# A change to a kernel

A Trainium2 kernel in raw Bass. Each change is traced through the code before it is run; then its result is given, and at the end why.

## The inputs

From the reference program:

~~~python
kernel_name = 'mk_gps_d1_gnn_r16_05cc9f'
~~~

The reference program's inputs, by name, type and shape:

~~~text
x: float32 [625, 1024]
src: int32 [20625]
dst: int32 [20625]
L0_gnn_W: float32 [1024, 1024]
L0_gnn_a: float32 [1, 2048]
L0_mix_w_qkv: float32 [3072, 1024]
L0_mix_w_out: float32 [1024, 1024]
L0_mix_b_out: float32 [1024]
L0_ffn_router_w: float32 [8, 1024]
L0_ffn_rg: float32 [8, 1024, 4096]
L0_ffn_ru: float32 [8, 1024, 4096]
L0_ffn_rd: float32 [8, 4096, 1024]
L0_ffn_sg: float32 [1024, 8192]
L0_ffn_su: float32 [1024, 8192]
L0_ffn_sd: float32 [8192, 1024]
~~~

## The kernel

This version passes the check below. Parts that the changes do not touch are left out, as marked.

~~~python
from contextlib import ExitStack
import numpy as np
import concourse.bass as bass
from concourse import mybir
F32 = mybir.dt.float32
F32R = mybir.dt.float32r
BF16 = mybir.dt.bfloat16
F16 = mybir.dt.float16
I32 = mybir.dt.int32
U32 = mybir.dt.uint32
ALU = mybir.AluOpType
ACT = mybir.ActivationFunctionType
AXX = mybir.AxisListType.X
P = 128
N = 625
TP = 125
NT = N // TP
D = 1024
KT = D // P
HALF = 512
E = 8
CAP = int(1.25 * N / E)
IR = 4 * D
IS = 8 * D
NE = 20625
EC = NE // TP
EG = 28
NG = 6
ECP = EG * NG
DIGIT = 4096.0
SC = (N + 1) // 2
# ... lines 32 to 35 left out
PAIRS = HEADS // 2
EPS = 1e-5
RMS_EPS = float(np.finfo(np.float32).eps)
FMAX = float(np.finfo(np.float32).max)
# ... lines 40 to 45 stand in the diff
STEPS = E * Q
# ... lines 47 to 53 stand in the diff
G_K, G_V, G_Q, G_OUT = 4, 8, 12, 16
ACT_CHUNKS = (3, 5, 7, 9, 12, 14, 16, 18, 21, 23, 25, 27)
SLOTS = 7
DVE_ONEHOTS = 2 * EG - len(ACT_CHUNKS)
# ... lines 58 to 61 left out
AGG_BANK = (7, 0, 1, 2)
V_BANK = (3, 4, 1, 2, 0)
KV_BANK = (3, 4, 1)
Q_PARTS = ((0, 1), (2,), (3,), ())
# ... lines 66 to 74 stand in the diff
        self.last_unit = [max(u for u in range(U) if self.source(u)[0] == b) for b in range(BLK)]
    def shared(self, u):
        return self.s <= u < self.s + 4
    def source(self, u):
        def rows(half):
            return lambda t: t[:, half * 1024:(half + 1) * 1024]
        def columns(j):
            return lambda t: t[:].rearrange("p (k n) -> p k n", k=KT)[:, :, j * P:(j + 1) * P]
        if self.shared(u):
            return (self.s + (u - self.s) % 2 * 2) // 2, columns((u - self.s) // 2)
        return u // 2, rows(u % 2)
    def view(self, t, u):
# ... lines 87 to 94 stand in the diff
    def sem(name):
        if name not in sems:
            sems[name] = ctx.enter_context(nc.semaphore(name))
        return sems[name]
# ... lines 99 to 108 left out
    resid = place("resid", [TP, NT, D], F32)
# ... lines 110 to 123 left out
    c_hi = [place(f"c_hi{s}", [P, 1024], F32R) for s in range(RING)]
    c_lo = [place(f"c_lo{s}", [P, 1024], F32R) for s in range(RING)]
    xgT_hi = place("xgT_hi", [P, KT * CAP], F32R)
    xgT_lo = place("xgT_lo", [P, KT * CAP], F32R)
    sh_hi = place("sh_hi", [P, 2, NP2], F32R)
    sh_lo = place("sh_lo", [P, 2, NP2], F32R)
    s_silu = [place(f"s_silu{i}", [P, 314], F32) for i in range(2)]
    s_h = [place(f"s_h{i}", [P, 314], F32) for i in range(2)]
    r_silu = place("r_silu", [CAP, HALF], F32)
    r_h_at = here()
    r_h = [place(f"r_h{i}", [CAP, HALF], F32) for i in range(2)]
    hT_hi = place("hT_hi", [P, 8 * CAP], F32R)
    hT_lo = place("hT_lo", [P, 8 * CAP], F32R)
    eout = place("eout", [CAP, D], F32)
    out_at = here()
    eout_st = place("eout_st", [CAP, D], F32)
    xg = place("xg", [CAP, D], F32, at=out_at)
# ... lines 141 to 143 left out
    C = place("C", [TP, NT, SC, 2], F32)
    a_at = here()
    a_bc = place("a_bc", [TP, 2 * D], F32)
# ... lines 147 to 149 left out
    fm = [place(f"fm{i}", [P, HALF], F32) for i in range(2)]
    fe = [place(f"fe{i}", [P, HALF], F32) for i in range(2)]
    assert here() <= a_at + 2 * D * 4
    wl = [place(f"wl{i}", [P, 4 * D], F32, at=shared_at + i * 16384) for i in range(2)]
# ... lines 154 to 158 left out
    rw_in = place("rw_in", [E, D], F32)
    b_bc = place("b_bc", [TP, D], F32, at=rw_at)
# ... lines 161 to 179 left out
    sq = place("sq", [TP, D], F32, at=h_at + 2 * 4 * D)
# ... lines 181 to 198 left out
    rr = {n: place("rr_" + n, [TP, 8], F32) for n in
# ... lines 200 to 206 left out
    oh_d = [place(f"oh_d{i}", [TP, 640], BF16) for i in range(SLOTS)]
    oh_s = [place(f"oh_s{i}", [TP, 320], BF16) for i in range(SLOTS)]
# ... lines 209 to 224 left out
    S = place("S", [TP, NT, E, CAP], BF16, at=conv_at + 4 * 4096)
# ... lines 226 to 240 left out
    PS = [ctx.enter_context(nc.psum_tensor(f"ps{b}", [P, HALF], F32)) for b in range(8)]
# ... lines 242 to 259 left out
    YT0 = OUT0 + 2 * NT + 4 * 2
# ... lines 261 to 267 left out
        t, half = divmod(j, 2)
# ... lines 269 to 278 left out
    def _(sp):
# ... lines 280 to 294 left out
        def step(e, q, order=STEP):
# ... lines 296 to 300 left out
            for b, v in enumerate(blocks):
                if b >= RAW:
                    sp.wait_ge(sem("lo_done"), count(e, q, U, U + order.last_unit[b - RAW] + 1))
                else:
                    sp.wait_ge(sem("lo_done"), count(e, q, U, STEP.last_unit[b - RAW + BLK] + 1))
# ... lines 306 to 312 left out
        for t in range(NT):
            sp.wait_ge(sem("sd_added"), count(E - 1, Q - 1, 2 * NT, 2 * t + 2 + ONE))
# ... lines 315 to 317 left out
    def _(pool):
        chain = [0]
        def link(ins):
            chain[0] += 1
            ins.then_inc(sem("pool_chain"), 1)
            pool.wait_ge(sem("pool_chain"), chain[0])
# ... lines 324 to 332 left out
        link(nc.gpsimd.affine_select(out=ident[:], in_=ones[:], pattern=[[-1, P]], compare_op=ALU.is_equal,
                                     fill=0.0, base=0, channel_multiplier=1))
        link(nc.gpsimd.memset(ones_b[:], 1.0))
        link(nc.gpsimd.affine_select(out=tri[:], in_=ones_b[:], pattern=[[1, P]], compare_op=ALU.is_gt,
                                     fill=0.0, base=0, channel_multiplier=-1))
# ... lines 338 to 349 left out
        with pool.Fori(0, NG) as gr:
            pool.wait_ge(sem("digits"), gr * 2 + 2)
            nc.gpsimd.tensor_tensor(Ci[:, :, :, 0], Ci[:, :, :, 0], v_lo[:], ALU.add).then_inc(sem("counted"), 1)
            nc.gpsimd.tensor_tensor(Ci[:, :, :, 1], Ci[:, :, :, 1], v_int[:], ALU.add).then_inc(sem("counted"), 1)
# ... lines 354 to 357 left out
        for t in range(NT):
            nc.gpsimd.tensor_tensor(resid[:, t, :], resid[:, t, :], b_bc[:], ALU.add).then_inc(sem("biased"), 1)
# ... lines 360 to 399 left out
    def _(act):
        def count_group(gr, extra):
            for i, c in enumerate(ACT_CHUNKS):
                col = gr * EG + c
                if c >= SLOTS:
                    act.wait_ge(sem("onehot_used"), gr * (EG - 1) + (c - SLOTS + 1))
# ... lines 406 to 416 left out
            for dt in range(NT):
                act.wait_ge(sem("count_done"), gr * NT + dt + 1)
                if dt == 0:
                    act.wait_ge(sem("counted"), gr * 2 + 2)
                nc.scalar.copy(v_int[:, dt, :], PS[dt][0:TP, 0:SC]).then_inc(sem("count_out"), 1)
# ... lines 422 to 429 left out
        def std(tile):
            def f():
                act.wait_ge(sem("var_done"), tile)
                nc.scalar.activation(rstd[:, 0:1], mv[:, 0, 1:2], ACT.Sqrt).then_inc(sem("std_done"), 1)
# ... lines 434 to 436 left out
            nc.scalar.copy(part[0], part[2]).then_inc(sem("turned_hi"), 1)
# ... lines 438 to 456 left out
        for half in range(2):
            for t in range(NT):
                act.wait_ge(sem("proj"), proj_n(2 * half + 1, t))
                nc.scalar.copy(h[:, t, half * HALF:(half + 1) * HALF], PS[t][0:TP, :]).then_inc(sem("h_out"), 1)
# ... lines 461 to 466 left out
        for t in range(NT):
            feature_exp(t, TP, HALF)
# ... lines 469 to 475 left out
        for t in range(NT):
            feature_exp(NT + t, TP, HALF)
            if t < 4:
                w_part(G_V, t)
        for j in range(2 * NT):
            feature_exp(2 * NT + j, TP, HALF)
        for half in range(2):
# ... lines 483 to 490 left out
        for n in range(2 * PAIRS):
            g, i = divmod(n, 4)
# ... lines 493 to 505 left out
                w_part(g, i)
        for t in range(NT):
            act.wait_ge(sem("var_done"), NT + t + 1)
# ... lines 509 to 522 stand in the diff
            nc.scalar.copy(lgT[:, o:o + w], PS[hf][0:2 * E, 0:w]).then_inc(sem("lgT_out"), 1)
        def softmax_exp():
            act.wait_ge(sem("lg_done"), 1)
            nc.scalar.activation(rt["pr"][:], rt["lg"][:], ACT.Exp).then_inc(sem("pr_done"), 1)
        def step(e, q, order=STEP, routing=False):
            def hi(u):
                r, part = order.source(u)
                act.wait_ge(sem(f"raw_in{r % RAW}"), count(e, q, 16 * BLK // RAW, 16 * (r // RAW + 1)))
                act.wait_ge(sem("unit_used"), count(e, q, U, u + 1 - RING + USED0))
                nc.scalar.copy(order.view(c_hi[u % RING], u), part(raw[r % RAW])).then_inc(sem("hi_done"), 1)
            def silu_routed(b):
                act.wait_ge(sem("unit_used"), count(e, q, U, order.a_end[b] + USED0))
                act.wait_ge(sem("h_done"), count(e, q, 2, b + ONE))
                nc.scalar.activation(r_silu[:], PS[order.a_bank[b]][0:CAP, :], ACT.Silu).then_inc(sem("silu_done"), 1)
            def silu_shared(n):
                if n % 2 == 0:
                    act.wait_ge(sem("s_half"), count(e, q, 2, n // 2 + 1))
                else:
# ... lines 541 to 547 stand in the diff
                nc.scalar.copy(hT_hi[:, b * 4 * CAP:(b + 1) * 4 * CAP],
                               PS[T_BANK[b]][:, 0:4 * CAP]).then_inc(sem("thi_done"), 1)
            def tokens_hi(half):
                act.wait_ge(sem("xgT_ps"), e * 2 + (half + 1))
                nc.scalar.copy(xgT_hi[:, half * 4 * CAP:(half + 1) * 4 * CAP],
                               PS[A0 + half][:, 0:4 * CAP]).then_inc(sem("xg_hi"), 1)
            if order is LAST:
                for u in range(18):
                    hi(u)
                silu_routed(0)
# ... lines 558 to 569 stand in the diff
                return
# ... lines 571 to 577 stand in the diff
                hi(3)
            else:
                for u in range(10):
                    hi(u)
            silu_shared(0)
            silu_shared(1)
            if routing:
                act.wait_ge(sem("tok_ps"), 1)
                for u in range(4, 10):
                    hi(u)
# ... lines 588 to 591 left out
            hi(10)
            hi(11)
# ... lines 594 to 596 left out
            for u in range(12, 22):
                hi(u)
            silu_routed(0)
            for u in range(22, 28):
                hi(u)
            turned_hi(0)
            silu_routed(1)
            hi(28)
            hi(29)
# ... lines 606 to 611 left out
        for q in range(Q):
            step(E - 1, q, LAST if q == Q - 1 else STEP)
    @block.vector
    def _(dve):
        chain = [0]
        def link(ins):
            chain[0] += 1
            ins.then_inc(sem("dve_chain"), 1)
            dve.wait_ge(sem("dve_chain"), chain[0])
        V = nc.vector
# ... lines 622 to 629 left out
        link(V.tensor_scalar(dig_f[:], dig_f[:], DIGIT - 1.0, 1.0, ALU.mult, ALU.add))
        V.tensor_scalar(src_n[:], src_f[:], -1.0, None, ALU.mult).then_inc(sem("idx"), 1)
        V.tensor_scalar(dig_n[:], dig_f[:], -1.0, None, ALU.mult).then_inc(sem("indices"), 1)
# ... lines 633 to 645 left out
        def count_group(gr, first, between):
            for c in range(EG):
                col = gr * EG + c
                if c >= SLOTS:
                    dve.wait_ge(sem("onehot_used"), gr * (EG - 1) + (c - SLOTS + 1))
                elif not first and c < SLOTS - 1:
                    dve.wait_ge(sem("onehot_used"), gr * (EG - 1) + (c - SLOTS + 2))
                elif not first:
                    dve.wait_ge(sem("count_done"), gr * NT)
                V.tensor_scalar(oh_d[c % SLOTS][:, 0:626], iota_h[:, 0:626], dst_f[:, bass.ds(col, 1)], None,
                                ALU.is_equal).then_inc(sem("onehot"), 1)
                if c not in ACT_CHUNKS:
                    V.tensor_scalar(oh_s[c % SLOTS][:, 0:314], iota_h[:, 0:314], src_f[:, bass.ds(col, 1)],
                                    dig_f[:, bass.ds(col, 1)], ALU.is_equal, ALU.mult).then_inc(sem("onehot"), 1)
                if c in between:
                    between[c]()
        def first_layernorm(gr):
            def stats():
                for half in range(2):
                    V.bn_stats(st6[:, 0, half, :],
                               xf[:, bass.ds((gr - 1) * D + half * HALF, HALF)]).then_inc(sem("ln"), 1)
# ... lines 667 to 670 left out
                V.tensor_scalar(mv[:, 0, 1:2], mv[:, 0, 1:2], EPS, None, ALU.add).then_inc(sem("var_done"), 1)
            def apply():
                dve.wait_ge(sem("std_done"), gr)
                V.reciprocal(rstd[:, 0:1], rstd[:, 0:1]).then_inc(sem("ln"), 1)
                dve.wait_ge(sem("ln"), gr * 4)
                V.tensor_scalar(xnf[:, bass.ds((gr - 1) * D, D)], xf[:, bass.ds((gr - 1) * D, D)], mv[:, 0, 0:1],
                                rstd[:, 0:1], ALU.subtract, ALU.mult).then_inc(sem("xn_done"), 1)
# ... lines 678 to 685 left out
        def split_lo(n, part):
            dve.wait_ge(sem("turned_hi"), n + 1)
            V.tensor_tensor(part[1], part[2], part[0].bitcast(F32), ALU.subtract).then_inc(sem("turned_lo"), 1)
# ... lines 689 to 701 left out
        for t in range(NT):
# ... lines 703 to 706 left out
            V.tensor_scalar(diag[:, t, :], ident[0:TP, 0:TP], al[:, t, 0:1], None,
                            ALU.mult).then_inc(sem("diag_done"), 1)
# ... lines 709 to 718 left out
        def feature_map(n, ps, parts, cols, dest):
            dve.wait_ge(sem("fe_done"), n + 1)
            V.scalar_tensor_tensor(out=dest, in0=ps, scalar=0.0, in1=fe[n % 2][0:parts, 0:cols], op0=ALU.max,
                                   op1=ALU.add).then_inc(sem("fe_used"), 1)
        def k_map(half, t, g, between=None):
# ... lines 724 to 742 left out
        def edge_weights(dt):
            dve.wait_ge(sem("ez_done"), dt + 1)
            V.scalar_tensor_tensor(out=Cf[:, dt, 0:N], in0=zt[dt % 2][:], scalar=FMAX, in1=Ci[:, dt, 0:N],
                                   op0=ALU.min, op1=ALU.mult).then_inc(sem("ez_used"), 1)
        for dt in range(NT):
# ... lines 748 to 751 left out
            V.scalar_tensor_tensor(out=zt[dt % 2][:], in0=zt[dt % 2][:], scalar=SLOPE, in1=zt[dt % 2][:],
                                   op0=ALU.mult, op1=ALU.max).then_inc(sem("z_done"), 1)
# ... lines 754 to 764 left out
        for j in range(2 * NT):
# ... lines 766 to 771 left out
            V.tensor_scalar(gscr[j % 2][:], ps, rinv[:, t:t + 1], 0.0, ALU.mult, ALU.max).then_inc(sem("agg_used"), 1)
            dve.wait_ge(sem("agg_used"), j + 1)
            V.tensor_tensor(r, r, gscr[j % 2][:], ALU.add).then_inc(sem("agg_out"), 1)
            dve.wait_ge(sem("agg_out"), j + 1)
            dve.wait_ge(sem("fe_done"), nf + 1)
            V.scalar_tensor_tensor(out=r, in0=fe[nf % 2][0:TP, :], scalar=-1.0, in1=r, op0=ALU.add,
                                   op1=ALU.add).then_inc(sem("fe_used"), 1)
# ... lines 779 to 783 left out
        for b, (j0, cnt) in enumerate(TRIPLES):
            dve.wait_ge(sem("KV_ps"), b + 1)
            ps = PS[KV_BANK[b]][:, 0:cnt * VW].rearrange("p (j c) -> p j c", j=cnt)
            for i in range(2):
                o = slice(i * HD, (i + 1) * HD)
                V.tensor_copy(KV[o, j0:j0 + cnt, o], ps[o, :, o]).then_inc(sem("KV_out"), 1)
                V.tensor_copy(KV[o, j0:j0 + cnt, P + i:P + i + 1], ps[o, :, P:P + 1]).then_inc(sem("KV_out"), 1)
        for n in range(2 * PAIRS):
            j, hf = divmod(n, 2)
            o, w = HALVES[hf]
# ... lines 794 to 803 left out
        for t in range(NT + 1):
            if t < NT:
# ... lines 806 to 808 left out
                for ps, (j0, cnt) in zip(banks, TRIPLES):
                    V.tensor_scalar(dn[:, j0:j0 + cnt, :], ps[:, :, P:VW], 1e-6, None, ALU.add).then_inc(sem("dn"), 1)
                dve.wait_ge(sem("dn"), 3 * (t + 1))
                link(V.reciprocal(dr[:], dn[:]))
                if t >= 2:
                    dve.wait_ge(sem("turned"), OUT0 + 2 * (t - 1))
                for ps, (j0, cnt) in zip(banks, TRIPLES):
                    ins = V.tensor_tensor(
                        att[t % 2][:, j0 * P:(j0 + cnt) * P].rearrange("p (j two m) -> p j two m", j=cnt, two=2),
                        ps[:, :, 0:P].rearrange("p j (two m) -> p j two m", two=2),
                        dr[:, j0:j0 + cnt, :].unsqueeze(3).to_broadcast([TP, cnt, 2, HD]), ALU.mult)
# ... lines 820 to 823 left out
        def residual_add(half, t):
            dve.wait_ge(sem("proj"), proj_n(G_OUT + 2 * half + 1, t))
            r = resid[:, t, half * HALF:(half + 1) * HALF]
            V.tensor_tensor(r, PS[t][0:TP, :], r, ALU.add).then_inc(sem("o_out"), 1)
            dve.wait_ge(sem("o_out"), half * NT + t + 1)
            link(V.bn_stats(st6[:, t, half, :], r))
        def normalize(t):
            dve.wait_ge(sem("std_done"), NT + t + 1)
            link(V.reciprocal(rstd[:, t:t + 1], rstd[:, t:t + 1]))
            V.tensor_scalar(y[:, t, :], resid[:, t, :], mv[:, t, 0:1], rstd[:, t:t + 1], ALU.subtract,
                            ALU.mult).then_inc(sem("y_done"), 1)
# ... lines 835 to 842 left out
        for t in range(NT):
            residual_add(1, t)
            link(V.bn_aggr(mv[:, t, :], st6[:, t, :, :]))
            V.tensor_scalar(mv[:, t, 1:2], mv[:, t, 1:2], EPS, None, ALU.add).then_inc(sem("var_done"), 1)
# ... lines 847 to 849 left out
        for j in range(2 * NT):
            split_lo(YT0 + j, tokens_part(yT_hi, yT_lo, YT0 + j, j))
        T = rt
# ... lines 853 to 863 stand in the diff
            link(V.tensor_copy(T["lg"][:], lgs[:, :, 0, :]))
            link(V.tensor_tensor(T["lg"][:], T["lg"][:], lgs[:, :, 1, :], ALU.add))
            link(V.tensor_tensor(T["lg"][:], T["lg"][:], wide(rr["r"]), ALU.mult))
            link(V.tensor_reduce(rr["mx"][:, 0:NT], T["lg"][:], AXX, ALU.max))
            V.tensor_tensor(T["lg"][:], T["lg"][:], wide(rr["mx"]), ALU.subtract).then_inc(sem("lg_done"), 1)
            dve.wait_ge(sem("pr_done"), 1)
            link(V.tensor_reduce(rr["sum"][:, 0:NT], T["pr"][:], AXX, ALU.add))
            link(V.reciprocal(rr["sum"][:, 0:NT], rr["sum"][:, 0:NT]))
            link(V.tensor_tensor(T["pr"][:], T["pr"][:], wide(rr["sum"]), ALU.mult))
# ... lines 873 to 883 left out
            V.tensor_tensor(mask[:], T["oh1"][:], T["oh2"][:], ALU.add).then_inc(sem("mask_done"), 1)
            link(V.tensor_tensor(rr["den"][:, 0:NT], T["v8"][:, :, 0], T["v8"][:, :, 1], ALU.add))
            link(V.reciprocal(rr["den"][:, 0:NT], rr["den"][:, 0:NT]))
        def slots():
# ... lines 888 to 890 left out
            link(V.tensor_scalar(T["t1"][:], T["rank"][:], 1.0, None, ALU.add))
            link(V.tensor_tensor(T["t1"][:], T["t1"][:], mask[:], ALU.mult))
# ... lines 893 to 896 left out
        def slot_tokens():
            dve.wait_ge(sem("tok_ps"), 1)
            link(V.tensor_copy(slot_tok[:], PS[TOK_BANK][0:CAP, 0:2 * E].rearrange("p (e two) -> p e two", two=2)[:, :, 0]))
            link(V.scalar_tensor_tensor(out=slot_tok[:], in0=PS[TOK_BANK][0:CAP, 0:2 * E].rearrange("p (e two) -> p e two", two=2)[:, :, 1],
                                        scalar=float(TP), in1=slot_tok[:], op0=ALU.mult, op1=ALU.add))
            V.tensor_copy(tok_u[:], slot_tok[:]).then_inc(sem("tok_done"), 1)
        def choice_rows():
# ... lines 904 to 906 left out
            link(V.tensor_tensor(T["slot"][:], T["slot"][:], iotaslot[:].unsqueeze(1).to_broadcast(bc), ALU.add))
            for c, (oh, kv_, ps_) in enumerate((("oh1", "k1", "p1"), ("oh2", "k2", "p2"))):
                link(V.tensor_tensor(T["t1"][:], T[oh][:], T["keep"][:], ALU.mult))
                link(V.tensor_reduce(rr[kv_][:, 0:NT], T["t1"][:], AXX, ALU.add))
                link(V.tensor_tensor(T["t2"][:], T[oh][:], T["slot"][:], ALU.mult))
                link(V.tensor_reduce(rr[ps_][:, 0:NT], T["t2"][:], AXX, ALU.add))
                link(V.tensor_copy(pos_u[:, c, 0:NT], rr[ps_][:, 0:NT]))
                link(V.tensor_tensor(rr[kv_][:, 0:NT], rr[kv_][:, 0:NT], rr["den"][:, 0:NT], ALU.mult))
                link(V.tensor_tensor(wts[:, c, 0:NT], rr[kv_][:, 0:NT], T["v8"][:, :, c], ALU.mult))
        V.memset(PS[R0][0:CAP, :], 0.0).then_inc(sem("rd_clear"), 1)
        V.memset(PS[R0 + 1][0:CAP, :], 0.0).then_inc(sem("rd_clear"), 1)
        dve.wait_ge(sem("rd_clear"), 2)
        def routed_add(used, cleared):
            dve.wait_ge(sem("unit_used"), used)
            dve.wait_ge(sem("eout_clear"), cleared)
            for half in range(2):
                r = eout[:, half * HALF:(half + 1) * HALF]
                V.tensor_tensor(r, PS[R0 + half][0:CAP, :], r, ALU.add).then_inc(sem("rd_added"), 1)
        def choices_add(t0, t1):
            for t in range(t0, t1):
                for c in range(2):
                    dve.wait_ge(sem(f"g_in{c}_{t}"), 16)
                    link(V.scalar_tensor_tensor(out=resid[:, t, :], in0=got[c][t][:], scalar=wts[:, c, t:t + 1],
                                                in1=resid[:, t, :], op0=ALU.mult, op1=ALU.add))
        def step(e, q, order=STEP, routing=False):
            def lo(u):
                r, part = order.source(u)
                dve.wait_ge(sem("hi_done"), count(e, q, U, u + 1))
                V.tensor_tensor(order.view(c_lo[u % RING], u), part(raw[r % RAW]),
                                order.view(c_hi[u % RING], u).bitcast(F32), ALU.subtract).then_inc(sem("lo_done"), 1)
            def routed_inner(b):
                dve.wait_ge(sem("silu_done"), count(e, q, 6, order.silu_r + b + 1))
                V.tensor_tensor(r_h[b][:], PS[order.a_bank[b] + 1][0:CAP, :], r_silu[:], ALU.mult).then_inc(sem("h_done"), 1)
            def shared_inner(n):
# ... lines 941 to 947 stand in the diff
                dve.wait_ge(sem("sh_hi_done"), count(e, q, 4, n + 1))
                V.tensor_tensor(sh_lo[:, j, o:o + w], s_h[hf][:, 0:w], sh_hi[:, j, o:o + w].bitcast(F32),
                                ALU.subtract).then_inc(sem("sh_ready"), 1)
            def turned_lo(b):
                s = slice(b * 4 * CAP, (b + 1) * 4 * CAP)
# ... lines 953 to 955 left out
            def tokens_lo(half):
                s = slice(half * 4 * CAP, (half + 1) * 4 * CAP)
                dve.wait_ge(sem("xg_hi"), e * 2 + (half + 1))
                V.tensor_tensor(xgT_lo[:, s], PS[A0 + half][:, 0:4 * CAP], xgT_hi[:, s].bitcast(F32),
                                ALU.subtract).then_inc(sem("xgT_ready"), 1)
            def shared_add(n):
                t, half = divmod(n, 2)
                r = resid[:, t, half * HALF:(half + 1) * HALF]
                dve.wait_ge(sem("sd_done"), count(e, q, 2 * NT, n + 1))
                V.tensor_tensor(r, PS[X0 + n % 4][0:TP, :], r, ALU.add).then_inc(sem("sd_added"), 1)
            cleared = e + (1 if q == 0 else 2)
            if order is LAST:
# ... lines 968 to 985 stand in the diff
                shared_inner(1)
                choices_add(0, 2)
                shared_inner(2)
# ... lines 989 to 992 left out
                        choices_add(n // 2 + 1, n // 2 + 2)
                    shared_add(n)
                return
# ... lines 996 to 1001 stand in the diff
                slots()
                shared_inner(0)
                slot_tokens()
# ... lines 1005 to 1007 left out
                for u in range(4, 10):
                    lo(u)
                shared_inner(2)
            else:
                for u in range(10):
                    lo(u)
# ... lines 1014 to 1019 left out
            lo(10)
            lo(11)
# ... lines 1022 to 1024 left out
            for u in range(12, 22):
                lo(u)
            routed_inner(0)
            for u in range(22, 27):
                lo(u)
            shared_add(0)
            lo(27)
            turned_lo(0)
# ... lines 1033 to 1035 left out
            lo(28)
            shared_add(3)
            lo(29)
            for n in range(4, 2 * NT):
                shared_add(n)
            turned_lo(1)
        for name in ("h_done", "sh_mult", "tlo_done", "sd_added"):
            dve.sem_inc(sem(name), ONE)
# ... lines 1044 to 1048 left out
        for q in range(Q):
            step(E - 1, q, LAST if q == Q - 1 else STEP)
    @block.tensor
    def _(pe):
# ... lines 1053 to 1071 stand in the diff
        def turn_tokens(n, src_, j):
            if n >= len(fill_banks(n)):
                pe.wait_ge(sem("turned_lo"), n + 1 - len(fill_banks(n)))
            for k in range(4):
# ... lines 1076 to 1078 left out
        def turn(g, i):
# ... lines 1080 to 1083 left out
            pe.wait_ge(sem("turned_lo"), max(n - 1, 2 * NT))
# ... lines 1085 to 1089 left out
        def group_ready(g):
            if g < G_K:
                pe.wait_ge(sem("w_lo"), g + 1)
            else:
                pe.wait_ge(sem("turned_lo"), fill_w(g, 3) + 1)
        def project(g, t, l_hi, l_lo, bank):
            ts = slice(t * TP, (t + 1) * TP)
            ps = PS[bank][0:TP, (g % 2) * GW:(g % 2 + 1) * GW]
            for k in range(KT):
                MM(ps, l_hi[:, k, ts], wT_hi[g % 2][:, k, :], start=(k == 0), stop=False)
                MM(ps, l_hi[:, k, ts], wT_lo[g % 2][:, k, :], start=False, stop=False)
                m = MM(ps, l_lo[:, k, ts], wT_hi[g % 2][:, k, :], start=False, stop=(k == KT - 1))
# ... lines 1102 to 1107 left out
        pe.wait_ge(sem("turned_lo"), 2 * NT)
# ... lines 1109 to 1112 left out
        for g in range(G_K):
            group_ready(g)
            for t in range(NT):
                if g == 0:
                    pe.wait_ge(sem("turned_lo"), 2 * t + 2)
# ... lines 1118 to 1122 left out
        for g in range(G_K, G_V):
            group_ready(g)
            for t in range(NT):
# ... lines 1126 to 1130 left out
                if g == G_K + 1 and t == 0:
                    pe.wait_ge(sem("diag_done"), NT)
                    pe.wait_ge(sem("rwT_lo"), 1)
                    for s in range(4):
                        m = MM(PS[7][0:TP, s * TP:(s + 1) * TP], ones[0:TP, 0:TP], diag[:, s, :], start=True, stop=True)
                    m.then_inc(sem("albc_ps"), 1)
                if g == G_K + 1 and t == 1:
                    pe.wait_ge(sem("albc_out"), 1)
                    MM(PS[7][0:TP, 0:TP], ones[0:TP, 0:TP], diag[:, 4, :], start=True,
# ... lines 1140 to 1204 left out
        for t in range(NT + 1):
            if t < NT:
                if t >= 2:
                    pe.wait_ge(sem("att_done"), t - 1)
                for b, (j0, cnt) in zip(ATT_BANK[t % 2], TRIPLES):
                    for j in range(j0, j0 + cnt):
                        m = MM(PS[b][0:TP, (j - j0) * VW:(j - j0 + 1) * VW], qT[:, j, t * TP:(t + 1) * TP], KV[:, j, :],
# ... lines 1212 to 1217 left out
        for g in range(G_OUT, G_OUT + 4):
            group_ready(g)
            for t in range(NT):
                if g == G_OUT:
                    pe.wait_ge(sem("turned_lo"), OUT0 + 2 * t + 2)
# ... lines 1223 to 1228 left out
        pe.sem_inc(sem("unit_used"), USED0)
        for j in range(2 * NT):
            pe.wait_ge(sem("y_done"), j // 2 + 1)
            turn_tokens(YT0 + j, y[:, j // 2, :], j)
        pe.wait_ge(sem("turned_lo"), YT0 + 2 * NT)
        pe.wait_ge(sem("o_out"), 2 * NT)
        pe.wait_ge(sem("const_done"), 1)
        for hf, (o, w) in enumerate(HALVES):
            for k in range(KT):
                lw = rwT[:, k * 2 * E:k * 2 * E + P]
                MM(PS[hf][:, 0:w], lw, yT_hi[:, k, o:o + w], start=(k == 0), stop=False)
                m = MM(PS[hf][:, 0:w], lw, yT_lo[:, k, o:o + w], start=False, stop=(k == KT - 1))
# ... lines 1241 to 1245 left out
        def ranks():
            pe.wait_ge(sem("mask_done"), 1)
            for t in range(NT):
                for s in range(t + 1):
                    m = MM(PS[RANK_BANK][0:TP, t * E:(t + 1) * E], (tri if s == t else ones_b)[0:TP, 0:TP], mask[:, s, :],
                           start=(s == 0), stop=(s == t))
            m.then_inc(sem("rank_ps"), 1)
        def slot_tokens():
            pe.wait_ge(sem("S_done"), 1)
            for e in range(E):
                for t in range(NT):
                    m = MM(PS[TOK_BANK][0:CAP, 2 * e:2 * e + 2], S[:, t, e, :], tok_b[:, t, :],
                           start=(t == 0), stop=(t == NT - 1))
            m.then_inc(sem("tok_ps"), 1)
        def step(e, q, order=STEP, routing=False):
            def split(u):
                pe.wait_ge(sem("lo_done"), count(e, q, U, U + u + 1))
            def three(out_, l_hi, l_lo, r_hi, r_lo, first, last):
                MM(out_, l_hi, r_hi, start=first, stop=False)
                MM(out_, l_hi, r_lo, start=False, stop=False)
                return MM(out_, l_lo, r_hi, start=False, stop=last)
            def routed_up(b, parts=(0, 1)):
                for i in parts:
                    for k in range(KT):
                        u = order.gate[b] + 4 * i + k // 2
                        if k % 2 == 0:
                            split(u)
                        c = slice((k % 2) * HALF, (k % 2 + 1) * HALF)
                        xs = slice(k * CAP, (k + 1) * CAP)
                        m = three(PS[order.a_bank[b] + i][0:CAP, :], xgT_hi[:, xs], xgT_lo[:, xs],
                                  c_hi[u % RING][:, c], c_lo[u % RING][:, c], k == 0, k == KT - 1)
                        if k % 2:
                            m.then_inc(sem("unit_used"), 1)
            def shared_up(n):
                j, hf = divmod(n, 2)
                o, w = HALVES[hf]
                for i in range(2):
                    u = order.s + 2 * j + i
# ... lines 1284 to 1290 stand in the diff
                if not hf:
                    m.then_inc(sem("s_half"), 1)
            def turn_inner(b):
                for k in range(4):
                    m = TR(PS[T_BANK[b]][:, k * CAP:(k + 1) * CAP], r_h[b][:, k * P:(k + 1) * P],
                           ident[0:CAP, 0:CAP])
                    if b == 1 and k == 0 and order is STEP:
                        m.then_inc(sem("unit_used"), 1)
                m.then_inc(sem("t_done"), 1)
            def turn_expert():
                pe.wait_ge(sem("xg_in"), e * 16 + 16)
                pe.wait_ge(sem("tlo_done"), count(e, q, 2, ONE))
                for half in range(2):
                    for k in range(4):
# ... lines 1305 to 1326 stand in the diff
                    u = order.rd + k
                    if k % 4 == 0:
                        pe.wait_ge(sem("tlo_done"), count(e, q, 2, k // 4 + 1 + ONE))
                    split(u)
                    xs = slice(k * CAP, (k + 1) * CAP)
                    for half in range(2):
                        c = slice(half * HALF, (half + 1) * HALF)
                        m = three(PS[R0 + half][0:CAP, :], hT_hi[:, xs], hT_lo[:, xs],
                                  c_hi[u % RING][:, c], c_lo[u % RING][:, c], k == 0, k == 7)
                    m.then_inc(sem("unit_used"), 1)
            if order is LAST:
                pe.wait_ge(sem("tlo_done"), count(e, q, 2, ONE))
                routed_up(0)
                pe.wait_ge(sem("sd_added"), count(e, q, 2 * NT, ONE))
                routed_up(1, (0,))
                pe.wait_ge(sem("h_done"), count(e, q, 2, 1 + ONE))
# ... lines 1343 to 1346 left out
                pe.wait_ge(sem("h_done"), count(e, q, 2, 2 + ONE))
                turn_inner(1)
                routed_down(2, 8)
                shared_up(0)
# ... lines 1351 to 1359 stand in the diff
            if routing:
                ranks()
            shared_up(1)
            if routing:
                slot_tokens()
            elif q == 0:
# ... lines 1366 to 1370 left out
            pe.wait_ge(sem("sh_mult"), count(e, q, 4, 1 + ONE))
            shared_up(3)
            pe.wait_ge(sem("xgT_ready"), e * 2 + 2)
            pe.wait_ge(sem("tlo_done"), count(e, q, 2, ONE))
            routed_up(0)
            pe.wait_ge(sem("sh_mult"), count(e, q, 4, 3 + ONE))
# ... lines 1377 to 1383 stand in the diff
        for q in range(Q):
            step(0, q, routing=(q == 0))
        with pe.Fori(1, E - 1) as e:
            for q in range(Q):
                step(e, q)
        for q in range(Q):
            step(E - 1, q, LAST if q == Q - 1 else STEP)
# ... lines 1391 to 1393 left out
def kernel(**inputs):
# ... lines 1395 to 1404 left out
    res = nc.dram_tensor("out_0", (N, D), _mybir.dt.float32, kind="ExternalOutput").ap()
# ... lines 1406 to 1408 left out
~~~

## The check

Each version is built for the chip and then run in the instruction-level simulator with its race detector on. The run must end, and the outputs must be finite and agree with the reference within bounds. A version can fail by a data race, a semaphore race, a deadlock, NaN or inf, wrong values, a read of memory that it has not written, or a refusal by the build. The simulator fills memory that was never written with NaN and refuses most reads of bytes that still belong to an earlier tile.

## Change 1, to the kernel above

~~~diff
--- before.py
+++ after.py
@@ -40,6 +40,7 @@
 SLOPE = 0.1
 Q = 4
 U = 30
+TOGETHER = 3
 RING = 10
 RAW = 3
 BLK = 15
@@ -47,7 +48,6 @@
 USED0 = RING + 1
 ONE = 1
 A0, X0, R0 = 0, 2, 6
-S_BANK = (X0, X0 + 2, R0, X0)
 T_BANK = (A0 + 1, A0)
 TB = (5, 6, 7)
 GW = 256
@@ -66,9 +66,10 @@
 Q_BANK = (7, 2, 0, 3, 4, 1)
 ATT_BANK = ((4, 1, 7), (2, 0, 3))
 class Order:
-    def __init__(self, s, gate, sd, rd, a_bank):
+    def __init__(self, s, gate, sd, rd, a_bank, s_bank):
         self.s, self.gate, self.sd, self.rd = s, gate, sd, rd
         self.a_bank = a_bank
+        self.s_bank = s_bank
         self.s_end = (s + 2, s + 4)
         self.a_end = (gate[0] + 8, gate[1] + 8)
         self.silu_s, self.silu_r = (0, 4) if s < gate[0] else (2, 0)
@@ -87,8 +88,8 @@
         return t[:].rearrange("p (k n) -> p k n", k=KT) if self.shared(u) else t[:]
 def count(e, q, per_step, n):
     return e * (Q * per_step) + (q * per_step + n)
-STEP = Order(s=0, gate=(4, 12), sd=20, rd=22, a_bank=(A0, R0))
-LAST = Order(s=24, gate=(0, 8), sd=28, rd=16, a_bank=(A0, X0))
+STEP = Order(s=0, gate=(4, 12), sd=20, rd=22, a_bank=(A0, R0), s_bank=(X0, X0 + 2, R0, X0))
+LAST = Order(s=24, gate=(0, 8), sd=28, rd=16, a_bank=(A0, X0), s_bank=(X0, X0 + 2, R0, A0))
 def build(nc, x, src, dst, W, a, w_qkv, w_out, b_out, router_w, rg, ru, rd, sg, su, sd, out):
     ctx = ExitStack()
     sems = {}
@@ -509,14 +510,17 @@
             nc.scalar.activation(rstd[:, t:t + 1], mv[:, t, 1:2], ACT.Sqrt).then_inc(sem("std_done"), 1)
         for t in range(NT):
             act.wait_ge(sem("y_done"), t + 1)
-            if t:
-                act.wait_ge(sem("ms_done"), t)
-            nc.scalar.activation(sq[:], y[:, t, :], ACT.Square,
-                                 accum_out=rr["ms"][:, t:t + 1]).then_inc(sem("ms_done"), 1)
             for j in (2 * t, 2 * t + 1):
                 split_hi(YT0 + j, tokens_part(yT_hi, yT_lo, YT0 + j, j))
-        act.wait_ge(sem("rms_done"), 1)
-        nc.scalar.activation(rr["r"][:, 0:NT], rr["ms"][:, 0:NT], ACT.Sqrt).then_inc(sem("rms_sqrt"), 1)
+        def squares():
+            for t in range(NT):
+                if t:
+                    act.wait_ge(sem("ms_done"), t)
+                nc.scalar.activation(sq[:], y[:, t, :], ACT.Square,
+                                     accum_out=rr["ms"][:, t:t + 1]).then_inc(sem("ms_done"), 1)
+        def rms_root():
+            act.wait_ge(sem("rms_done"), 1)
+            nc.scalar.activation(rr["r"][:, 0:NT], rr["ms"][:, 0:NT], ACT.Sqrt).then_inc(sem("rms_sqrt"), 1)
         def logits_out(hf):
             act.wait_ge(sem("lgT_ps"), hf + 1)
             o, w = HALVES[hf]
@@ -541,7 +545,7 @@
                     act.wait_ge(sem("unit_used"), count(e, q, U, order.s_end[n // 2] + USED0))
                 act.wait_ge(sem("sh_mult"), count(e, q, 4, max(n - 1, 0) + ONE))
                 w = HALVES[n % 2][1]
-                nc.scalar.activation(s_silu[n % 2][:, 0:w], PS[S_BANK[n]][:, 0:w],
+                nc.scalar.activation(s_silu[n % 2][:, 0:w], PS[order.s_bank[n]][:, 0:w],
                                      ACT.Silu).then_inc(sem("silu_done"), 1)
             def turned_hi(b):
                 act.wait_ge(sem("t_done"), count(e, q, 2, b + 1))
@@ -558,12 +562,11 @@
                 for u in range(18, 21):
                     hi(u)
                 turned_hi(0)
-                for u in range(21, 25):
+                for u in range(21, 24):
                     hi(u)
                 silu_routed(1)
-                hi(25)
                 turned_hi(1)
-                for u in range(26, 30):
+                for u in range(24, 30):
                     hi(u)
                 for n in range(4):
                     silu_shared(n)
@@ -571,7 +574,9 @@
             if routing:
                 hi(0)
                 hi(1)
+                squares()
                 logits_out(0)
+                rms_root()
                 logits_out(1)
                 hi(2)
                 softmax_exp()
@@ -853,11 +858,12 @@
         bc = [TP, NT, E]
         def wide(v):
             return v[:, 0:NT].unsqueeze(2).to_broadcast(bc)
-        dve.wait_ge(sem("ms_done"), NT)
-        V.tensor_scalar(rr["ms"][:, 0:NT], rr["ms"][:, 0:NT], 1.0 / D, RMS_EPS, ALU.mult,
-                        ALU.add).then_inc(sem("rms_done"), 1)
-        dve.wait_ge(sem("rms_sqrt"), 1)
-        link(V.reciprocal(rr["r"][:, 0:NT], rr["r"][:, 0:NT]))
+        def rsqrt_squares():
+            dve.wait_ge(sem("ms_done"), NT)
+            V.tensor_scalar(rr["ms"][:, 0:NT], rr["ms"][:, 0:NT], 1.0 / D, RMS_EPS, ALU.mult,
+                            ALU.add).then_inc(sem("rms_done"), 1)
+            dve.wait_ge(sem("rms_sqrt"), 1)
+            link(V.reciprocal(rr["r"][:, 0:NT], rr["r"][:, 0:NT]))
         def choose():
             dve.wait_ge(sem("lg_ps"), 1)
             lgs = PS[4][0:TP, 0:NT * 2 * E].rearrange("p (t two e) -> p t two e", t=NT, two=2)
@@ -941,7 +947,7 @@
                 j, hf = divmod(n, 2)
                 o, w = HALVES[hf]
                 dve.wait_ge(sem("silu_done"), count(e, q, 6, order.silu_s + n + 1))
-                V.tensor_tensor(s_h[hf][:, 0:w], PS[S_BANK[n] + 1][:, 0:w], s_silu[hf][:, 0:w],
+                V.tensor_tensor(s_h[hf][:, 0:w], PS[order.s_bank[n] + 1][:, 0:w], s_silu[hf][:, 0:w],
                                 ALU.mult).then_inc(sem("sh_mult"), 1)
                 dve.wait_ge(sem("sh_mult"), count(e, q, 4, n + 1 + ONE))
                 V.tensor_copy(sh_hi[:, j, o:o + w], s_h[hf][:, 0:w]).then_inc(sem("sh_hi_done"), 1)
@@ -968,18 +974,18 @@
                 for u in range(10):
                     lo(u)
                 routed_add(count(e, q, U, USED0), cleared)
-                for u in range(10, 18):
+                for u in range(10, 16):
                     lo(u)
                 routed_inner(0)
-                for u in range(18, 21):
+                for u in range(16, 21):
                     lo(u)
                 turned_lo(0)
-                for u in range(21, 25):
+                for u in range(21, 23):
                     lo(u)
                 routed_inner(1)
-                lo(25)
+                lo(23)
                 turned_lo(1)
-                for u in range(26, 30):
+                for u in range(24, 30):
                     lo(u)
                 routed_add(count(e, q, U, order.rd + 8 + USED0), cleared)
                 shared_inner(0)
@@ -996,6 +1002,7 @@
             if routing:
                 lo(0)
                 lo(1)
+                rsqrt_squares()
                 choose()
                 lo(2)
                 lo(3)
@@ -1053,19 +1060,28 @@
         MM = nc.tensor.matmul
         TR = nc.tensor.transpose
         def count_group(gr):
-            for c in range(EG):
+            def chunk_ready(c):
                 pe.wait_ge(sem("onehot"), gr * DVE_ONEHOTS + 2 * (c + 1) - sum(a <= c for a in ACT_CHUNKS))
                 if c in ACT_CHUNKS:
                     pe.wait_ge(sem("onehot_act"), gr * len(ACT_CHUNKS) + ACT_CHUNKS.index(c) + 1)
+            def count_chunk(c, dt):
+                m = MM(PS[dt][0:TP, 0:SC], oh_d[c % SLOTS][:, dt * TP:(dt + 1) * TP], oh_s[c % SLOTS][:, 0:SC],
+                       start=(c == 0), stop=(c == EG - 1))
+                if c == EG - 1:
+                    m.then_inc(sem("count_done"), 1)
+                elif dt == NT - 1:
+                    m.then_inc(sem("onehot_used"), 1)
+            for c in range(EG - TOGETHER):
+                chunk_ready(c)
                 for dt in range(NT):
                     if c == 0 and not (isinstance(gr, int) and gr == 0):
                         pe.wait_ge(sem("count_out"), gr * NT - (NT - 1 - dt))
-                    m = MM(PS[dt][0:TP, 0:SC], oh_d[c % SLOTS][:, dt * TP:(dt + 1) * TP], oh_s[c % SLOTS][:, 0:SC],
-                           start=(c == 0), stop=(c == EG - 1))
-                    if c == EG - 1:
-                        m.then_inc(sem("count_done"), 1)
-                    elif dt == NT - 1:
-                        m.then_inc(sem("onehot_used"), 1)
+                    count_chunk(c, dt)
+            for c in range(EG - TOGETHER, EG):
+                chunk_ready(c)
+            for dt in range(NT):
+                for c in range(EG - TOGETHER, EG):
+                    count_chunk(c, dt)
         count_group(0)
         with pe.Fori(1, NG) as gr:
             count_group(gr)
@@ -1284,7 +1300,7 @@
                     split(u)
                     for k in range(KT):
                         c = slice(k * P, (k + 1) * P)
-                        m = three(PS[S_BANK[n] + i][:, 0:w], c_hi[u % RING][:, c], c_lo[u % RING][:, c],
+                        m = three(PS[order.s_bank[n] + i][:, 0:w], c_hi[u % RING][:, c], c_lo[u % RING][:, c],
                                   yT_hi[:, k, o:o + w], yT_lo[:, k, o:o + w], k == 0, k == KT - 1)
                     if hf:
                         m.then_inc(sem("unit_used"), 1)
@@ -1305,22 +1321,20 @@
                         c = (4 * half + k) * P
                         m = TR(PS[A0 + half][:, k * CAP:(k + 1) * CAP], xg[:, c:c + P], ident[0:CAP, 0:CAP])
                     m.then_inc(sem("xgT_ps"), 1)
-            def shared_down():
-                pe.wait_ge(sem("sh_ready"), count(e, q, 4, 4))
-                split(order.sd)
-                split(order.sd + 1)
-                for n in range(2 * NT):
-                    t, half = divmod(n, 2)
-                    if n >= 4:
-                        pe.wait_ge(sem("sd_added"), count(e, q, 2 * NT, n - 3 + ONE))
-                    c = slice(half * HALF, (half + 1) * HALF)
-                    for j in range(2):
-                        u = order.sd + j
-                        ts = slice(t * TP, (t + 1) * TP)
-                        m = three(PS[X0 + n % 4][0:TP, :], sh_hi[:, j, ts], sh_lo[:, j, ts],
-                                  c_hi[u % RING][:, c], c_lo[u % RING][:, c], j == 0, j == 1)
-                        if n == 2 * NT - 1 and j == 0:
-                            m.then_inc(sem("unit_used"), 1)
+            def shared_down(n, tiles=(0, 1)):
+                t, half = divmod(n, 2)
+                if n >= 4:
+                    pe.wait_ge(sem("sd_added"), count(e, q, 2 * NT, n - 3 + ONE))
+                c = slice(half * HALF, (half + 1) * HALF)
+                for j in tiles:
+                    u = order.sd + j
+                    split(u)
+                    ts = slice(t * TP, (t + 1) * TP)
+                    m = three(PS[X0 + n % 4][0:TP, :], sh_hi[:, j, ts], sh_lo[:, j, ts],
+                              c_hi[u % RING][:, c], c_lo[u % RING][:, c], j == 0, j == 1)
+                    if n == 2 * NT - 1 and j == 0:
+                        m.then_inc(sem("unit_used"), 1)
+                if 1 in tiles:
                     m.then_inc(sem("sd_done"), 1)
             def routed_down(k0, k1):
                 for k in range(k0, k1):
@@ -1351,9 +1365,13 @@
                 shared_up(1)
                 pe.wait_ge(sem("rd_added"), count(e, q, 2, 4))
                 shared_up(2)
-                pe.wait_ge(sem("sh_mult"), count(e, q, 4, 1 + ONE))
                 shared_up(3)
-                shared_down()
+                pe.wait_ge(sem("sh_ready"), count(e, q, 4, 2))
+                for n in range(4):
+                    shared_down(n, (0,))
+                pe.wait_ge(sem("sh_ready"), count(e, q, 4, 4))
+                for n in range(2 * NT):
+                    shared_down(n, (1,) if n < 4 else (0, 1))
                 return
             pe.wait_ge(sem("sd_added"), count(e, q, 2 * NT, ONE))
             shared_up(0)
@@ -1377,7 +1395,9 @@
             routed_up(1)
             pe.wait_ge(sem("h_done"), count(e, q, 2, 1 + ONE))
             turn_inner(0)
-            shared_down()
+            pe.wait_ge(sem("sh_ready"), count(e, q, 4, 4))
+            for n in range(2 * NT):
+                shared_down(n)
             pe.wait_ge(sem("h_done"), count(e, q, 2, 2 + ONE))
             turn_inner(1)
             routed_down(0, 8)
~~~

### Trace

1. The diff, in order.
 - `TOGETHER = 3`; `S_BANK` becomes `order.s_bank`: STEP (2,4,6,2), LAST (2,4,6,0).
 - ACT: the squares leave the y loop and become `squares()`; `rms_root()` is split off. Both run in the routing step. They touch `sq`, `y`, `rr["ms"]`, `rr["r"]`, `ms_done`, `rms_done`, `rms_sqrt`.
 - ACT `silu_shared` and DVE `shared_inner` take the new banks.
 - ACT and DVE orders in LAST are moved around `silu_routed`, `routed_inner`, `turned_hi`, `turned_lo`.
 - DVE: `rsqrt_squares()` runs after `lo(1)`.
 - PE: `count_group` does chunks 25..27 bank by bank; `shared_down(n, tiles)` is split, and LAST runs tile 0 of n=0..3 early and loses one `sh_mult` wait.

2. Names. `A0, X0, R0 = 0, 2, 6` stands above `class Order`, so both constructors resolve. The three uses of `S_BANK` (ACT, DVE, PE) are all replaced, inside `step`, which has `order` as a parameter.

3. `count_group`, last chunks. Slots are c % 7: 25→4, 26→5, 27→6. Could a producer need one of these chunks consumed before PE gets past `chunk_ready(27)`? Chunk 27 is made after `onehot_used >= gr*27 + 21`, that is, chunks 0..20. PE has run 0..24 by then. `chunk_ready(27)` waits for onehot 56 − 12 = 44 per group, equal to `DVE_ONEHOTS`; chunk 26 waits for 54 − 11 = 43. No cycle.

4. Release of these slots. At dt=4, chunks 25 and 26 each increment `onehot_used`, so the group still totals 27. The next group's c=4 waits for gr*27 − 1, which is chunk 25; c=5 waits for gr*27, chunk 26; c=6 waits for `count_done` gr*5. The Trainium skill's TensorE page states that MATMULs complete in program order, so the increment on dt=4 covers dt=0..3. c=0 waits for gr*27 − 5, chunk 21, still in the first loop.

5. Banks in that loop. `count_done` fires on chunk 27 for each dt, after which ACT copies `PS[dt]`. PE has by then moved to bank dt+1. The next write to PS[dt] is c=0 of the next group, behind `count_out >= gr*NT - (NT-1-dt)`. Start at c=0 and stop at c=27 are kept, with the same sum order per bank.

6. `squares()`. Is `y` final? The retained loop waits `y_done` t+1 for every t on the same ACT queue. `accum_out` columns are separate, and `sq` reuse is held by `ms_done` t. Each semaphore keeps its total of five (`ms_done`) and one (`rms_done`, `rms_sqrt`).

7. Cycle between ACT and DVE? ACT: hi(0), hi(1), squares, logits_out(0), rms_root, logits_out(1). DVE: lo(0), lo(1), then `ms_done` 5, `rms_done`, `rms_sqrt`. rms_root needs `rms_done`, which needs lo(0), lo(1) and the squares; these need hi(0), hi(1) and the squares, all earlier on ACT. logits_out(0) needs `lgT_ps` 1, from PE work that needs the YT splits, done before either step begins. hi(0) needs unit_used 2 against the initial 11. No cycle there. `choose()` multiplies by `rr["r"]` after the linked reciprocal.

8. Does `sq`, at `h_at + 2*4*D`, or `y` now share bytes with something live? The newly earlier writers are c_hi[0..1] and c_lo[0..1]. The rings are placed without `at=`, but the placements of y, raw and h, and the SP lines that gate the first loads, are left out. yT was already written between squares in the old loop, so it is disjoint. Block 3 reuses raw[0] only after lo(2), which follows `choose()`. The printed lines show no overlap; this remains the least visible point.

9. LAST, ACT and DVE order. ACT: hi 0..17, silu_routed(0), hi 18..20, turned_hi(0), hi 21..23, silu_routed(1), turned_hi(1), hi 24..29. DVE: lo 0..15, routed_inner(0), lo 16..20, turned_lo(0), lo 21..22, routed_inner(1), lo 23, turned_lo(1), lo 24..29. Does hi(17), ahead of silu_routed(0), starve now that lo 16 and 17 come later? It reads block 8 in raw[2], loaded after block 5's lo(11), which precedes routed_inner(0). hi(18) needs block 9, so lo(13); hi(20) block 10, so lo(15). Both are present. hi(22) and hi(23) need block 11, so lo(17), which precedes turned_lo(0).

10. Ring limits there. hi(23) needs units 0..13 used; routed_up(0) and routed_up(1) free them. silu_routed(1) needs 16 units, from lo 15. DVE reaches routed_inner(1) after lo(22). PE's turn_inner(1) follows h_done 2, and turned_hi(1) stands directly behind silu_routed(1). routed_down reaches unit 23 with lo(23) before turned_lo(1); k=4 waits tlo 2. hi(24..29) needs at most units 0..19. Blocks 12, 13, 14 need lo(19), lo(21), lo(23), all before lo(24). The PE lines 1343–1346 are left out, but the units they can use have their producers ahead.

11. shared_up(3) in LAST now writes banks 0 and 1, without the `sh_mult` wait. Who last read those? Bank 0: silu_routed(0), turned_hi(1), turned_lo(1). Bank 1: routed_inner(0), turned_hi(0), turned_lo(0). routed_down(2, 8) at k=4 waits `tlo_done` 2 + ONE, and turned_lo follows `thi_done`. The removed wait protected banks 2 and 3, not used by n=3 any more. Later, ACT reads 0 and DVE reads 1 behind `unit_used` 28 and `silu_done`.

12. Early tile 0. Banks 2..5 get n=0..3. `sh_ready` 2 means shared_inner(0) and (1) are done: banks 2, 3 and 4, 5 read, and sh_hi and sh_lo j=0 written in both halves. DVE meanwhile writes j=1, other bytes. Is a group broken by staying open? The Trainium skill's PSUM page says a first matmul clears its whole bank; each of the four groups has its own bank, and nothing writes 2..5 until tile 1 resumes. start is on j=0 and stop on j=1.

13. Counts. `sd_done` comes under `if 1 in tiles`: four in the second pass for n<4, then six, total ten. unit_used for tile 0 fires only at n=9. n=4 waits sd_added 1 + ONE, met by shared_add(0) after its sd_done. For `sh_ready` 4, DVE needs shared_inner(2) and (3), which depend on shared_up(2) and (3), already issued. In STEP the split of sd+1 only moves behind tile 0.

14. Weighing. Counts, bank owners and queue orders close on printed lines. The riskiest new access is shared_up(3) into banks 0 and 1, closed by the `tlo_done` wait at k=4; the late read of `y` and write of `sq` rest on placements left out. The forecast is that the version passes.

Verdict before the run: it passes the check (chance of passing: 84 in 100).

### Result

The version failed with a data race.

~~~text
RaceCondition: Single-core race (core 0)
WRITE(ps6) without proper synchronization with prior op READ(ps6) which is DVE instruction #638, but this WRITE is only synchronized with DVE instructions through #637.
Prior Instruction I-4510 : DVE TensorTensor wait:S[turned_hi]>=92 out=[dt.float32r@yT_lo_62_set+2879:[[5008, 128], [626, 4], [1, 125]]] in=[dt.float32@ps6_set:[[512, 128], [1, 500]], dt.float32@yT_hi_61_set+2879:[[5008, 128], [626, 4], [1, 125]]] op=AluOpType.subtract  update:S[turned_lo]++1
Current Instruction I-4515 : DVE Memset out=[dt.float32@ps6_set:[[512, 97], [1, 512]]] mode=Const constant=0  update:S[rd_clear]++1
~~~

## Trying a fix

The writer is I-4515, the DVE memset of `PS[R0]`, bank 6. The unfinished reader is I-4510, a `split_lo` that waits for `turned_hi` 92, so n = 91. Its yT offset 2879 = 4*626 + 375 gives t = 3, half 1, so j = 7 and `YT0` = 84. The last split, n = 93, follows PE's turn, which likely waited for `turned_lo` 93 + 1 - 3 = 91. That vouches only for n = 0..90, hence "through #637". Before the change, the `rms_sqrt` wait and linked reciprocal stood between the splits and the memset. Moving them into `rsqrt_squares()` leaves queue order alone there. A repair must wait for all 94 splits. Placed before the first memset, `turned_lo` >= `YT0 + 2 * NT` also covers n = 92 before the bank 7 memset, and keeps the reciprocal late.

~~~diff
--- before.py
+++ after.py
@@ -920,4 +920,5 @@
                 link(V.tensor_tensor(rr[kv_][:, 0:NT], rr[kv_][:, 0:NT], rr["den"][:, 0:NT], ALU.mult))
                 link(V.tensor_tensor(wts[:, c, 0:NT], rr[kv_][:, 0:NT], T["v8"][:, :, c], ALU.mult))
+        dve.wait_ge(sem("turned_lo"), YT0 + 2 * NT)
         V.memset(PS[R0][0:CAP, :], 0.0).then_inc(sem("rd_clear"), 1)
         V.memset(PS[R0 + 1][0:CAP, :], 0.0).then_inc(sem("rd_clear"), 1)
~~~

The ten final splits precede the wait in the same queue, and PE already waits for the same total, so 94 is reachable and adds no cycle. Both memsets then follow every split's read. No count, bank or allocation changes. The remaining risk is a hidden fault: the later squares touch `sq` and `y`, whose neighbours are left out, and the LAST step has not yet run. The forecast is a pass. Chance of passing: 85 in 100.

The patched version passed the check.

The run confirms that the added wait closes the reported race and that no later fault stops the check; the patched version was not run on a chip. The patch cures the fault. It gives up the memsets starting before the last split has completed, and keeps `rsqrt_squares()` in the routing step. The lag of three behind n = 93 rests on left-out lines, as "likely" says; the wait does not depend on it. The words "must wait for all 94 splits" are too strict: if the fills go round `TB = (5, 6, 7)`, as n = 91 in bank 6 suggests, n = 93 reads bank 5, so a count of 92 covers the bank 6 memset and 93 covers both.

## Why change 1 failed

The deciding rule comes from the message: queue order on the DVE does not count as completion. Before the change, the moved block protected the memsets: `rms_done` was incremented after the splits on the DVE, the wait for `rms_sqrt` needed that increment, and `link(V.reciprocal(...))` waited on a still later DVE instruction.

Whether a chip would be harmed was not tried. The Trainium skill's VectorE page measures stale same-engine read-after-write without a wait, and its PSUM page calls the VectorE queue strict FIFO. The case here is another one, a write after an earlier instruction's read.

The trace in hindsight. Step 7 fell short. Of the moved DVE block it asked whether it makes a cycle and whether the reciprocal still precedes its use: "No cycle there. `choose()` multiplies by `rr["r"]` after the linked reciprocal." It did not ask what the block's waits had protected at the old place. Step 8 looked at `sq`, `y` and the rings, not at PSUM, so its list of newly earlier writers lacks the `rd_clear` memsets; no step visited them, though they are printed.

Reading straight down the DVE queue would have shown it: `split_lo(YT0 + j, ...)`, then definitions, then `V.memset(PS[R0][0:CAP, :], 0.0)`. The wait inside `split_lo` comes before its read and says nothing of that read's end. The kernel's own `link` after neighbouring DVE operations shows that order alone is not relied on.

Step 14's claim that "bank owners and queue orders close on printed lines" is therefore false for bank 6, and it named the wrong riskiest access. The recounted numbers of steps 3, 4, 9 and 10 hold: 44 and 43 one-hots, `gr*27 − 1`, lo(11) to lo(17) for blocks 8 to 11, and 14 and 16 used units.

To carry over. When a block with waits moves later on one engine's queue, check the instructions before and after the old place: an access after it may have been ordered with an earlier conflicting access to the same memory only by the moved block's waits.
